# A change to a kernel

A Trainium2 kernel in Tile for eight cores. Each change is traced through the code before it is run; then its result is given, and at the end why.

## The inputs

From the reference program:

~~~python
kernel_name = 'mk_flamingo_gated_d1_seqx_r2_091c78'
~~~

The reference program's inputs, by name, type and shape, before any split over the cores:

~~~text
x: bfloat16 [16, 256, 512]
ctx_1024: bfloat16 [16, 256, 512]
g_xattn: bfloat16 [1]
g_ffn: bfloat16 [1]
L0_xattn_Wq: bfloat16 [512, 512]
L0_xattn_Wk: bfloat16 [512, 512]
L0_xattn_Wv: bfloat16 [512, 512]
L0_xattn_Wo: bfloat16 [512, 512]
L0_xattn_bo: bfloat16 [512]
L0_ffn_router_w: bfloat16 [512, 8]
L0_ffn_w_gate: bfloat16 [8, 512, 256]
L0_ffn_w_up: bfloat16 [8, 512, 256]
L0_ffn_w_down: bfloat16 [8, 256, 512]
L0_ffn_ws_gate: bfloat16 [512, 512]
L0_ffn_ws_up: bfloat16 [512, 512]
L0_ffn_ws_down: bfloat16 [512, 512]
~~~

## The kernel

This version passes the check below.

~~~python
from concourse import mybir, bass
from concourse.libnrt import PhysicalAddress, get_dma_mask_from_physical, logical_to_physical_core_id
from concourse.masks import make_identity
BF = mybir.dt.bfloat16
F32 = mybir.dt.float32
AF = mybir.ActivationFunctionType
ALU = mybir.AluOpType
AX = mybir.AxisListType
SCALE = float(1.0 / (32.0 ** 0.5))
NEG = -1.0e30
def input_shard_spec():
    cores = ("core_a", "core_b", "hbm")
    return {"x": (cores, None, None), "ctx_1024": (cores, None, None)}
def kernel(tc, ins, outs):
    nc = tc.nc
    x, ctx, out = ins["x"], ins["ctx_1024"], outs[0]
    from contextlib import ExitStack
    with ExitStack() as st:
        sb = st.enter_context(tc.sbuf_pool(name="sb", bufs=1))
        wk = st.enter_context(tc.sbuf_pool(name="wk", bufs=2))
        ps = st.enter_context(tc.psum_pool(name="ps", bufs=1))
        dr = st.enter_context(tc.tile_pool(name="dr", bufs=1, space=bass.MemoryType.DRAM))
        def bank(dtype=F32, shape=None, tag="m", bufs=2, name="m"):
            return ps.tile(shape or [128, 512], dtype, tag=tag, bufs=bufs, name=name)
        every = []
        PE = mybir.EngineType.PE
        warm = sb.tile([128, 512], BF, name="warm")
        nc.vector.memset(warm[:], 0.0)
        half = sb.tile([128, 4], F32, name="half")
        nc.vector.memset(half[:], -0.5)
        tdum = sb.tile([128, 1], F32, name="tdum")
        nc.scalar.activation(out=tdum[:], in_=half[:, 0:1], func=AF.Exp)
        ident = sb.tile([128, 128], BF, name="ident")
        make_identity(nc, ident[:])
        maskU = sb.tile([128, 2, 128], BF, name="maskU")
        nc.gpsimd.memset(maskU[:], 0.0)
        nc.gpsimd.affine_select(
            out=maskU[:], in_=maskU[:], pattern=[[0, 2], [-1, 128]], compare_op=ALU.is_ge,
            fill=NEG, base=0, channel_multiplier=1,
        )
        xs = sb.tile([128, 4, 512], BF, name="xs")
        cT = [sb.tile([128, 4, 256], BF, name=f"cT{b}") for b in range(2)]
        xv = x.rearrange("b (t p) d -> p (b t) d", p=128)
        wkq = sb.tile([128, 8, 512], BF, name="wkq", tag="big0")
        wvo = sb.tile([128, 8, 512], BF, name="wvo", tag="big1")
        wT = {"k": wkq[:, 0:4, :], "q": wkq[:, 4:8, :], "v": wvo[:, 0:4, :], "o": wvo[:, 4:8, :]}
        wraw = {"q": sb.tile([128, 2, 512], BF, name="wraw")[:]}
        gx = sb.tile([128, 2], BF, name="gx")
        bo = sb.tile([128, 512], BF, name="bo")
        rw = sb.tile([128, 4, 8], BF, name="rw")
        wsg = sb.tile([128, 4, 512], BF, name="wsg")
        wsu = sb.tile([128, 4, 512], BF, name="wsu")
        wsd = sb.tile([128, 4, 512], BF, name="wsd")
        cflat = ctx.rearrange("b t d -> (b t) d")
        qv = ins["L0_xattn_Wq"].rearrange("(a p) d -> p a d", p=128)
        nc.sync.dma_start(out=xs[:, 0, :], in_=xv[:, 0, :])
        nc.scalar.dma_start(out=xs[:, 1, :], in_=xv[:, 1, :])
        nc.sync.dma_start_transpose(out=wT["k"][:, :, 0:256], in_=ins["L0_xattn_Wk"][0:256, :])
        nc.scalar.dma_start(out=wraw["q"], in_=qv[:, 0:2, :])
        nc.sync.dma_start_transpose(out=cT[0][:], in_=cflat[0:256, :])
        nc.sync.dma_start_transpose(out=wT["k"][:, :, 256:512], in_=ins["L0_xattn_Wk"][256:512, :])
        nc.scalar.dma_start(out=xs[:, 2:4, :], in_=xv[:, 2:4, :])
        nc.sync.dma_start_transpose(out=wT["v"], in_=ins["L0_xattn_Wv"][:, :])
        nc.sync.dma_start_transpose(out=wT["q"][:, :, 256:512], in_=ins["L0_xattn_Wq"][256:512, :])
        nc.sync.dma_start_transpose(out=cT[1][:], in_=cflat[256:512, :])
        nc.sync.dma_start_transpose(out=wT["o"], in_=ins["L0_xattn_Wo"][:, :])
        nc.gpsimd.dma_start(out=gx[:, 0:1], in_=ins["g_xattn"].rearrange("(a o) -> a o", a=1).broadcast_to([128, 1]))
        nc.gpsimd.dma_start(out=gx[:, 1:2], in_=ins["g_ffn"].rearrange("(a o) -> a o", a=1).broadcast_to([128, 1]))
        nc.gpsimd.dma_start(out=rw[:], in_=ins["L0_ffn_router_w"].rearrange("(a p) e -> p a e", p=128))
        nc.gpsimd.dma_start(out=bo[:], in_=ins["L0_xattn_bo"].rearrange("(a o) -> a o", a=1).broadcast_to([128, 512]))
        wg, wu, wd = [], [], []
        for e in range(8):
            g = sb.tile([128, 4, 256], BF, name=f"wg{e}")
            u = sb.tile([128, 4, 256], BF, name=f"wu{e}")
            wg.append(g)
            wu.append(u)
        def load_gu():
            nc.sync.dma_start(out=wsg[:], in_=ins["L0_ffn_ws_gate"].rearrange("(a p) f -> p a f", p=128))
            yield 1
            nc.sync.dma_start(out=wsu[:], in_=ins["L0_ffn_ws_up"].rearrange("(a p) f -> p a f", p=128))
            yield 1
            for e in range(8):
                nc.sync.dma_start(out=wg[e][:], in_=ins["L0_ffn_w_gate"][e].rearrange("(a p) f -> p a f", p=128))
                yield 1
                nc.sync.dma_start(out=wu[e][:], in_=ins["L0_ffn_w_up"][e].rearrange("(a p) f -> p a f", p=128))
                yield 1
        gu_loads = load_gu()
        for e in range(0, 8, 2):
            wd.append(sb.tile([128, 2, 2, 512], BF, name=f"wd{e}"))
        def load_down():
            nc.gpsimd.dma_start(out=wsd[:], in_=ins["L0_ffn_ws_down"].rearrange("(a p) f -> p a f", p=128))
            for e2 in range(4):
                nc.gpsimd.dma_start(
                    out=wd[e2][:], in_=ins["L0_ffn_w_down"][2 * e2 : 2 * e2 + 2].rearrange("e (a p) d -> p e a d", p=128)
                )
        def evac(out_ap, in_ap, eng):
            if eng == "a":
                nc.scalar.copy(out=out_ap, in_=in_ap)
            else:
                nc.vector.tensor_copy(out=out_ap, in_=in_ap)
        def ln_stats(src, name):
            mv = sb.tile([128, 2], F32, name=f"mv{name}")
            bs = wk.tile([128, 6], F32, name="bs")
            nc.vector.bn_stats(out=bs[:], in_=src)
            nc.vector.bn_aggr(out=mv[:], in_=bs[:])
            rs = sb.tile([128, 1], F32, name=f"rs{name}")
            nc.vector.tensor_scalar(out=rs[:], in0=mv[:, 1:2], scalar1=1e-5, scalar2=None, op0=ALU.add)
            nc.gpsimd.tensor_tensor(out=rs[:], in0=rs[:], in1=half[:, 0:1], op=ALU.pow)
            return mv, rs
        def ln_stats2(srcs, name):
            mv = [sb.tile([128, 2], F32, name=f"mv{name}{t}") for t in range(2)]
            rs = [sb.tile([128, 1], F32, name=f"rs{name}{t}") for t in range(2)]
            bs = [wk.tile([128, 6], F32, name="bs") for t in range(2)]
            def first(t):
                nc.vector.bn_stats(out=bs[t][:], in_=srcs[t])
            def aggr(t):
                nc.vector.bn_aggr(out=mv[t][:], in_=bs[t][:])
            def last(t):
                nc.vector.tensor_scalar(out=rs[t][:], in0=mv[t][:, 1:2], scalar1=1e-5, scalar2=None, op0=ALU.add)
                nc.gpsimd.tensor_tensor(out=rs[t][:], in0=rs[t][:], in1=half[:, 0:1], op=ALU.pow)
            return first, aggr, last, list(zip(mv, rs))
        def ln_norm(src, st_, dst):
            mv, rs = st_
            nc.vector.tensor_scalar(
                out=dst, in0=src, scalar1=mv[:, 0:1], scalar2=rs[:, 0:1], op0=ALU.subtract, op1=ALU.mult
            )
        def transpose_tok(src, dst, eng, tags="mm", qs=(0, 1)):
            for q in qs:
                pt = bank(BF, [128, 2, 256], tag=tags[q])
                for k2 in range(2):
                    kd = 2 * q + k2
                    for t in range(2):
                        nc.tensor.transpose(
                            pt[:, k2, t * 128 : (t + 1) * 128], src[:, t, kd * 128 : (kd + 1) * 128], ident[:]
                        )
                evac(dst[q][:], pt[:], eng[q])
        def flip_dma(src, dst):
            for t in range(2):
                nc.sync.dma_start_transpose(out=dst[:, :, t * 128 : (t + 1) * 128], in_=src[:, t, :])
        def transpose_w(n, half_, tag, eng):
            pt = bank(BF, [128, 4, 256], tag=tag)
            for kd in range(4):
                for o in range(2):
                    nc.tensor.transpose(
                        pt[:, kd, o * 128 : (o + 1) * 128], wraw[n][:, 2 * half_ + o, kd * 128 : (kd + 1) * 128], ident[:]
                    )
            dst = wT[n][:, :, half_ * 256 : (half_ + 1) * 256]
            if eng == "b":
                evac(dst[:, 0:2, :], pt[:, 0:2, :], "v")
                evac(dst[:, 2:4, :], pt[:, 2:4, :], "a")
            else:
                evac(dst, pt[:], eng)
            yield 530
        xT = [[sb.tile([128, 2, 256], BF, name=f"xT0_{q}") for q in range(2)], sb.tile([128, 4, 256], BF, name="xT1")]
        heads = {}
        vA = [sb.tile([128, 2, 16, 33], BF, name=f"vA{b}") for b in range(2)]
        xn = sb.tile([128, 4, 512], BF, name="xn", tag="cw1")
        for b in range(2):
            nc.gpsimd.memset(vA[b][:, :, :, 32:33], 1.0)
        def proj_T(n, b, hp, eng, tag="m", split=False):
            n_og = 1 if split else 2
            for g0 in range(2 * hp, 2 * hp + 2, n_og):
                p = bank(F32, [128, n_og, 256], tag=tag)
                dst = sb.tile([128, n_og, 256], BF, name=f"{n}T{b}_{g0}")
                for o2 in range(n_og):
                    og = g0 + o2
                    for kd in range(4):
                        nc.tensor.matmul(
                            p[:, o2, :], lhsT=wT[n][:, kd, og * 128 : (og + 1) * 128],
                            rhs=cT[b][:, kd, :] if n == "k" else half_of(xT[b], kd),
                            start=(kd == 0), stop=(kd == 3),
                        )
                    heads[n, b, og] = dst[:, o2, :]
                    if o2 < n_og - 1:
                        yield 525
                if n == "k":
                    evac(dst[:], p[:], eng)
                elif eng == "a":
                    nc.scalar.mul(out=dst[:], in_=p[:], mul=SCALE)
                else:
                    nc.vector.tensor_scalar(out=dst[:], in0=p[:], scalar1=SCALE, scalar2=None, op0=ALU.mult)
                yield 525
        def proj_v(b, t, eng, tag="m", h0=0, nh=16):
            p = bank(F32, [128, nh * 32], tag=tag)
            for kd in range(4):
                nc.tensor.matmul(
                    p[:], lhsT=cT[b][:, kd, t * 128 : (t + 1) * 128], rhs=wT["v"][:, kd, h0 * 32 : (h0 + nh) * 32],
                    start=(kd == 0), stop=(kd == 3),
                )
                if kd == 1:
                    yield 33 * nh
            evac(vA[b][:, t, h0 : h0 + nh, 0:32], p[:].rearrange("p (h d) -> p h d", h=nh), eng)
            yield 33 * nh
        def half_of(tiles, kd):
            return tiles[kd // 2][:, kd % 2, :] if isinstance(tiles, list) else tiles[:, kd, :]
        def run(g):
            for _ in g:
                pass
        ysb = [sb.tile([128, 2, 512], BF, name=f"ysb{b}") for b in range(2)]
        COLS = (slice(0, 128), slice(128, 384))
        def att_S(u):
            att_S1(u)
            att_max(u, 0)
            att_max(u, 1)
            att_exp(u)
        def att_S1(u):
            b, og, hf = u["id"]
            rs = (2 * hf, 2 * hf + 1)
            S = ps.tile([128, 2, 512], F32, tag="s", bufs=2, name="s")
            for i, r in enumerate(rs):
                nc.tensor.matmul(
                    S[:, i, :].rearrange("p (a k) -> p a k", a=4)[:, 0:3:2, :], lhsT=ident[:], rhs=maskU[:],
                    start=True, stop=False, skip_group_check=True,
                )
            for i, r in enumerate(rs):
                sl = slice(32 * r, 32 * r + 32)
                nc.tensor.matmul(
                    S[:, i, 0:128], lhsT=heads["q", b, og][sl, 0:128], rhs=heads["k", b, og][sl, 0:128],
                    start=False, stop=True, tile_position=(32 * r, 0), skip_group_check=True,
                )
            for i, r in enumerate(rs):
                sl = slice(32 * r, 32 * r + 32)
                nc.tensor.matmul(
                    S[:, i, 128:384], lhsT=heads["q", b, og][sl, 128:256], rhs=heads["k", b, og][sl, 0:256],
                    start=False, stop=True, tile_position=(32 * r, 0), skip_group_check=True,
                )
            u["S"] = S
            u["E"] = wk.tile([128, 2, 384], BF, name="E_", bufs=4)
        def att_max(u, t):
            u["m", t] = wk.tile([128, 2], F32, name=f"m{t}", bufs=3)
            nc.vector.tensor_reduce(
                out=u["m", t][:], in_=u["S"][:, :, COLS[t]], axis=AX.X, op=ALU.max, negate=True
            )
        def att_exp(u):
            for t in range(2):
                for i in range(2):
                    nc.scalar.activation(
                        out=u["E"][:, i, COLS[t]], in_=u["S"][:, i, COLS[t]], func=AF.Exp, bias=u["m", t][:, i : i + 1]
                    )
        def att_T(u, eng):
            u["P"] = wk.tile([128, 2, 384], BF, name="P", bufs=4)
            if eng == "dma":
                nc.sync.dma_start_transpose(
                    out=u["P"][:].rearrange("p h (c q) -> p (h c) q", c=3), in_=u["E"][:].rearrange("p h k -> p (h k)")
                )
                return
            pp = bank(BF, [128, 2, 384], tag="a")
            for i in range(2):
                for k3 in range(3):
                    nc.tensor.transpose(pp[:, i, k3 * 128 : (k3 + 1) * 128], u["E"][:, i, k3 * 128 : (k3 + 1) * 128], ident[:])
            evac(u["P"][:], pp[:], eng)
        def att_V(u, tag="a"):
            b, og, hf = u["id"]
            P = u["P"]
            Y = bank(F32, [128, 2, 2, 33], tag=tag)
            for i in range(2):
                h = og * 4 + 2 * hf + i
                nc.tensor.matmul(Y[:, 0, i, :], lhsT=P[:, i, 0:128], rhs=vA[b][:, 0, h, :], start=True, stop=True)
                nc.tensor.matmul(Y[:, 1, i, :], lhsT=P[:, i, 128:256], rhs=vA[b][:, 0, h, :], start=True, stop=False)
                nc.tensor.matmul(Y[:, 1, i, :], lhsT=P[:, i, 256:384], rhs=vA[b][:, 1, h, :], start=False, stop=True)
            rc = wk.tile([128, 2, 2, 1], F32, name="rc", bufs=3)
            nc.vector.reciprocal(out=rc[:], in_=Y[:, :, :, 32:33])
            nc.vector.tensor_tensor(
                out=ysb[b][:, :, (og * 4 + 2 * hf) * 32 : (og * 4 + 2 * hf + 2) * 32].rearrange("p a (h d) -> p a h d", h=2),
                in0=Y[:, :, :, 0:32], in1=rc[:].broadcast_to([128, 2, 2, 32]), op=ALU.mult,
            )
        tg = sb.tile([128, 2], F32, name="tg")
        xb = sb.tile([128, 4, 512], F32, name="xb", tag="big2")
        tgbo = sb.tile([128, 512], F32, name="tgbo")
        yT = [[sb.tile([128, 2, 256], BF, name=f"yT0_{q}") for q in range(2)], sb.tile([128, 4, 256], BF, name="yT1")]
        x2 = [sb.tile([128, 2, 512], F32, name=f"x2_{b}") for b in range(2)]
        x2n = [sb.tile([128, 2, 512], BF, name=f"x2n{b}") for b in range(2)]
        x2T = [[sb.tile([128, 2, 256], BF, name=f"x2T0_{q}") for q in range(2)], sb.tile([128, 4, 256], BF, name="x2T1")]
        wbc = [None, None]
        def post_steps(b):
            keep = {}
            def flip(src, dst, qs=(0, 1)):
                if b == 0:
                    transpose_tok(src, dst, "vv" if dst is yT[b] else "va", qs=qs)
                else:
                    flip_dma(src, dst)
            def s0(qs=(0, 1)):
                flip(ysb[b], yT[b], qs)
            def s1(t):
                p = bank(tag="ma"[b or t])
                for kd in range(4):
                    nc.tensor.matmul(
                        p[:], lhsT=half_of(yT[b], kd)[:, t * 128 : (t + 1) * 128], rhs=wT["o"][:, kd, :],
                        start=(kd == 0), stop=(kd == 3),
                    )
                nc.vector.scalar_tensor_tensor(
                    out=x2[b][:, t, :], in0=p[:], scalar=tg[:, 0:1], in1=xb[:, 2 * b + t, :], op0=ALU.mult, op1=ALU.add
                )
                if t == 0:
                    keep["f"] = ln_stats2([x2[b][:, k, :] for k in range(2)], f"f{b}")
                first, aggr, last, st_ = keep["f"]
                if t == 0:
                    first(0)
                else:
                    aggr(0)
                    first(1)
                    last(0)
                    aggr(1)
                    last(1)
                    keep[0], keep[1] = st_
            def s1b(ts_=(0, 1)):
                for t in ts_:
                    ln_norm(x2[b][:, t, :], keep[t], x2n[b][:, t, :])
            def s2():
                flip(x2n[b], x2T[b])
            wts = sb.tile([128, 2, 8], BF, name=f"wts{b}")
            def s3():
                lp = bank(F32, [128, 2, 8], tag="a")
                for t in range(2):
                    for kd in range(4):
                        nc.tensor.matmul(
                            lp[:, t, :], lhsT=half_of(x2T[b], kd)[:, t * 128 : (t + 1) * 128], rhs=rw[:, kd, :],
                            start=(kd == 0), stop=(kd == 3),
                        )
                lg = sb.tile([128, 2, 8], F32, name=f"lg{b}")
                nc.vector.tensor_copy(out=lg[:], in_=lp[:])
                srt = sb.tile([128, 2, 8], F32, name=f"srt{b}")
                ew = sb.tile([128, 2, 8], F32, name=f"ew{b}")
                sm = sb.tile([128, 2], F32, name=f"sm{b}")
                for t in range(2):
                    nc.vector.max(out=srt[:, t, :], in_=lg[:, t, :])
                nm = sb.tile([128, 2], F32, name=f"nm{b}")
                nc.vector.tensor_scalar(out=nm[:], in0=srt[:, :, 0], scalar1=-1.0, scalar2=None, op0=ALU.mult)
                for t in range(2):
                    nc.scalar.activation(
                        out=ew[:, t, :], in_=lg[:, t, :], func=AF.Exp, bias=nm[:, t : t + 1], accum_out=sm[:, t : t + 1]
                    )
                keep.update(lg=lg, srt=srt, ew=ew, sm=sm)
            def s3b():
                lg, srt, ew, sm = keep["lg"], keep["srt"], keep["ew"], keep["sm"]
                rsm = sb.tile([128, 2], F32, name=f"rsm{b}")
                nc.vector.reciprocal(out=rsm[:], in_=sm[:])
                for t in range(2):
                    nc.vector.scalar_tensor_tensor(
                        out=ew[:, t, :], in0=lg[:, t, :], scalar=srt[:, t, 5:6], in1=ew[:, t, :], op0=ALU.is_ge, op1=ALU.mult
                    )
                    nc.vector.tensor_scalar(
                        out=wts[:, t, :], in0=ew[:, t, :], scalar1=rsm[:, t : t + 1], scalar2=None, op0=ALU.mult
                    )
                wbc[b] = sb.tile([128, 8, 256], BF, name=f"wbc{b}", tag=f"cw{b}")
            def s4():
                pt = bank(BF, [8, 2, 128], tag="a")
                for t in range(2):
                    nc.tensor.transpose(pt[:, t, :], wts[:, t, :], ident[:])
                wT8 = sb.tile([8, 256], BF, name=f"wT8{b}")
                nc.vector.tensor_copy(out=wT8[:], in_=pt[:].rearrange("e t p -> e (t p)"))
                wd8 = dr.tile([8, 256], BF, name=f"wd8{b}")
                nc.sync.dma_start(out=wd8[:], in_=wT8[:])
                nc.sync.dma_start(
                    out=wbc[b][:].rearrange("p e t -> p (e t)"),
                    in_=wd8[:].rearrange("(o e) t -> o (e t)", o=1).broadcast_to([128, 2048]),
                )
            return s0, s1, s1b, s2, s3, s3b, s4
        hs = [sb.tile([128, 20, 256], BF, name=f"hs{b}", tag=f"big{3 + b}") for b in range(2)]
        def glu(b, k, tanh, own, pool_scale):
            wg_, wu_, f0, dst, e = (wsg, wsu, 256 * k, 2 * k, None) if k < 2 else (wg[k - 2], wu[k - 2], 0, 2 * k, k - 2)
            if own:
                g = bank(F32, [128, 2, 256])[:]
                u = bank(F32, [128, 2, 256])[:]
            else:
                gu = ps.tile([128, 2, 2, 256], F32, tag="s", bufs=2, name="s")
                g, u = gu[:, 0], gu[:, 1]
            def mm(w_, o, ft):
                fs = slice(f0 + ft * 128, f0 + (ft + 1) * 128)
                for kd in range(4):
                    nc.tensor.matmul(o[:, ft, :], lhsT=w_[:, kd, fs], rhs=half_of(x2T[b], kd), start=(kd == 0), stop=(kd == 3))
            s = wk.tile([128, 2, 256], BF, name="s_act", bufs=3)
            def act():
                if tanh:
                    th = wk.tile([128, 2, 256], F32, name="th", bufs=2)
                    nc.scalar.activation(out=th[:], in_=g, func=AF.Tanh, scale=0.5)
                    return th
                nc.scalar.activation(out=s[:], in_=g, func=AF.Silu)
            mm(wg_, g, 0)
            yield 525
            mm(wg_, g, 1)
            if own:
                th = act()
            yield 525
            mm(wu_, u, 0)
            yield 525
            mm(wu_, u, 1)
            if not own:
                th = act()
            if tanh:
                nc.vector.scalar_tensor_tensor(out=s[:], in0=th[:], scalar=1.0, in1=g, op0=ALU.add, op1=ALU.mult)
            sc = 0.5
            h = hs[b][:, dst : dst + 2, :] if e is None else wk.tile([128, 2, 256], BF, name="h", bufs=5)[:]
            if tanh:
                nc.vector.scalar_tensor_tensor(out=h, in0=u, scalar=sc, in1=s[:], op0=ALU.mult, op1=ALU.mult)
            else:
                nc.vector.tensor_tensor(out=h, in0=u, in1=s[:], op=ALU.mult)
            if e is not None:
                for ft in range(2):
                    (nc.gpsimd if pool_scale else nc.vector).tensor_tensor(
                        out=hs[b][:, dst + ft, :], in0=h[:, ft, :], in1=wbc[b][:, e, :], op=ALU.mult
                    )
            yield 525
        oc = [sb.tile([128, 512 if i < 3 else 256], BF, name=f"oc{i}") for i in range(5)]
        every.extend(sb.tile([128, 7, 512], BF, name=f"ev{c}", tag=f"big{c}") for c in range(3))
        PIECES = ((0, 0, 0, 512), (0, 1, 0, 512), (1, 0, 0, 512), (1, 1, 0, 256), (1, 1, 256, 256))
        def down(k):
            b, t, c0, n = PIECES[k]
            p = bank(F32, [128, n])
            ts_ = slice(t * 128, (t + 1) * 128)
            for j in range(20):
                rhs = wsd[:, j, c0 : c0 + n] if j < 4 else wd[(j - 4) // 4][:, (j - 4) // 2 % 2, (j - 4) % 2, c0 : c0 + n]
                nc.tensor.matmul(p[:], lhsT=hs[b][:, j, ts_], rhs=rhs, start=(j == 0), stop=(j == 19))
                if j % 2 == 1 and j < 19:
                    yield n
            nc.vector.scalar_tensor_tensor(
                out=oc[k][:], in0=p[:], scalar=tg[:, 1:2], in1=x2[b][:, t, c0 : c0 + n], op0=ALU.mult, op1=ALU.add
            )
            yield n
        def chain(*gs):
            for g in gs:
                yield from g
        def call(f, *a):
            f(*a)
            yield 500
        def pump(g, ns):
            while ns > 0:
                got = next(g, None)
                if got is None:
                    return
                ns -= got
        ET = mybir.EngineType
        mctx = tc.manual_schedule(engines={ET.PE, ET.DVE, ET.Activation, ET.Pool})
        mctx.__enter__()
        def heat(n):
            wps = bank(tag="a")
            for _ in range(n):
                nc.tensor.matmul(wps[:], lhsT=warm[:, 0:128], rhs=warm[:], start=True, stop=True)
        heat(10)
        ln0 = [ln_stats(xs[:, t, :], f"1_{t}") for t in range(2)]
        run(transpose_w("q", 0, "m", "a"))
        for t in range(2):
            ln_norm(xs[:, t, :], ln0[t], xn[:, t, :])
        transpose_tok(xn[:, 0:2, :], xT[0], "va", "ma")
        heat(2)
        run(proj_T("k", 0, 0, "a", tag="a"))
        run(proj_T("q", 0, 0, "v", split=True))
        units = [{"id": (b, og, hf)} for b in range(2) for og in range(4) for hf in range(2)]
        att_S(units[0])
        att_S(units[1])
        run(proj_T("k", 0, 1, "a"))
        ln1 = [ln_stats(xs[:, t, :], f"1_{t}") for t in (2, 3)]
        mctx.__exit__(None, None, None)
        mctx = tc.manual_schedule(engines={ET.PE, ET.Pool, ET.SP})
        mctx.__enter__()
        nc.scalar.activation(out=tg[:], in_=gx[:], func=AF.Tanh)
        fill = chain(
            proj_v(0, 0, "v"), proj_T("q", 0, 1, "a"), proj_v(0, 1, "v"), proj_T("k", 1, 0, "a"), proj_T("q", 1, 0, "a"),
            proj_T("k", 1, 1, "a"), proj_T("q", 1, 1, "a"), proj_v(1, 0, "a"), proj_v(1, 1, "a"),
        )
        p0 = post_steps(0)
        p1 = post_steps(1)
        moe0 = chain(*[glu(0, k, True, k < 2, True) for k in range(10)])
        BY_PE = (0, 1, 7)
        def t_dma(i):
            att_T(units[i], "dma")
            next(gu_loads, None)
            if i >= 10:
                next(gu_loads, None)
        for i in range(7):
            if i == 0:
                pump(fill, 350)
            if i == 2:
                flip_dma(xn[:, 2:4, :], xT[1])
            att_T(units[i], "va"[i] if i in BY_PE else "dma")
            if i >= 2:
                next(gu_loads, None)
            if i == 1:
                for t in (2, 3):
                    ln_norm(xs[:, t, :], ln1[t - 2], xn[:, t, :])
            att_S(units[i + 2])
            if i == 0:
                pump(fill, 350)
                nc.gpsimd.tensor_scalar(out=tgbo[:], in0=bo[:], scalar1=tg[:, 0:1], scalar2=None, op0=ALU.mult)
                for t in range(4):
                    nc.gpsimd.tensor_tensor(out=xb[:, t, :], in0=xs[:, t, :], in1=tgbo[:], op=ALU.add)
            elif i == 1:
                pump(fill, 2100)
            elif i == 2:
                pump(fill, 1050)
                att_V(units[0])
                att_V(units[1])
            else:
                pump(fill, 350)
                att_V(units[i - 2])
                if i < 6:
                    pump(fill, 350)
        mctx.__exit__(None, None, None)
        mctx = tc.manual_schedule(engines={ET.PE, ET.Pool, ET.SP, ET.DVE})
        mctx.__enter__()
        p0[0]((0,))
        pump(fill, 350)
        att_T(units[7], "a")
        att_S(units[9])
        att_V(units[5])
        att_S1(units[10])
        att_V(units[6])
        att_V(units[7], tag="m")
        att_max(units[10], 0)
        att_max(units[10], 1)
        att_exp(units[10])
        t_dma(8)
        pump(fill, 350)
        p0[0]((1,))
        t_dma(9)
        att_S(units[11])
        p0[1](0)
        p0[1](1)
        t_dma(10)
        p0[2]((0,))
        att_S1(units[12])
        att_max(units[12], 0)
        p0[2]((1,))
        att_max(units[12], 1)
        att_exp(units[12])
        run(fill)
        att_V(units[8])
        t_dma(11)
        att_S1(units[13])
        p0[3]()
        att_max(units[13], 0)
        att_max(units[13], 1)
        att_exp(units[13])
        att_V(units[9])
        mctx.__exit__(None, None, None)
        mctx = tc.manual_schedule(engines={ET.PE, ET.Pool, ET.SP})
        mctx.__enter__()
        for i in range(12, 18):
            if i < 16:
                t_dma(i)
            if i + 2 < 16:
                att_S(units[i + 2])
            pump(moe0, 700)
            att_V(units[i - 2])
            if i < 15:
                p0[i - 8]()
            pump(moe0, 700)
        for _ in gu_loads:
            pass
        p1[0]()
        load_down()
        pump(moe0, 4200)
        p1[1](0)
        p1[1](1)
        rest = chain(moe0, down(0), down(1))
        pump(rest, 5200)
        p1[2]()
        p1[3]()
        pump(rest, 5200)
        p1[4]()
        pump(rest, 1050)
        p1[5]()
        pump(rest, 1050)
        p1[6]()
        run(rest)
        moe1 = chain(*[glu(1, k, False, False, False) for k in range(10)])
        ov = out.rearrange("(r b) (t p) d -> b t p r d", b=2, t=2)
        every.extend(sb.tile([128, 7, 256], BF, name=f"ev{c}") for c in (3, 4))
        with tc.collective(replica_groups=[list(range(8))], shared_outs=[e[:] for e in every], sems=4) as cc:
            def phys(arm, rank):
                first = arm.logical - arm.logical % 8
                return logical_to_physical_core_id(first + rank, arm.node_id_4, trn_type="TRN2")
            def piece(k, r0, r1):
                b, t, c0, n = PIECES[k]
                return ov[b, t][:, r0:r1, c0 : c0 + n]
            def ship(sem, ks):
                for k in ks:
                    nc.scalar.dma_start(out=piece(k, 0, 1), in_=oc[k][:])
                dsts = [every[k][:] for k in ks]
                for arm in tc.SwitchCoreId([ET.Pool, ET.SP], n=256):
                    rank = arm.logical % 8
                    root = phys(arm, 0)
                    if rank == 0:
                        cc.wait_entry_barrier(synchronizes=dsts)
                        total = sum(
                            bin(get_dma_mask_from_physical(phys(arm, r), root)).count("1") for r in range(1, 8)
                        )
                        cc.wait_inc(cc.sems[sem], total * len(ks), acquire=dsts)
                        for k in ks:
                            nc.sync.dma_start(out=piece(k, 1, 8), in_=every[k][:])
                    else:
                        pa = PhysicalAddress.from_phys(root, node_id=arm.node_id_4)
                        for k in ks:
                            cc.remote_dma(
                                every[k][:, rank - 1, :], oc[k][:], remote_sem=cc.sems[sem],
                                pid=pa.pnc, routing_id=pa.rid,
                                dma_engine_mask=get_dma_mask_from_physical(int(arm.pa.phys), root),
                            )
            pump(moe1, 4200)
            ship(0, [0, 1])
            run(moe1)
            run(down(2))
            ship(1, [2])
            run(down(3))
            ship(2, [3])
            run(down(4))
            ship(3, [4])
        mctx.__exit__(None, None, None)
~~~

## The check

Each version is built for the chip and then run in the instruction-level simulator with its race detector on. The run must end, and the outputs must be finite and agree with the reference within bounds. A version can fail by a data race, a semaphore race, a deadlock, NaN or inf, wrong values, a read of memory that it has not written, or a refusal by the build. The simulator fills memory that was never written with NaN and refuses most reads of bytes that still belong to an earlier tile. Tile gives a tile its slot at its first write; tiles of one tag take their slots in the order in which the code first writes them, while other ready work may be reordered; a deadlock over slots is found when the kernel is built. The race detector takes semaphore waits and drains, with what follows from them, as order. Queue order serves between TensorE's matmuls and transposes, except in the row-tile case below; on another engine it does not order a compute instruction's write after an earlier compute instruction's read, whatever the distance. It also counts as data races, when nothing orders them, two engines on one PSUM bank and 32-partition quadrant, reads included; two matmuls from different row tiles of one tiling mode into one bank and quadrant; and two Pool instructions in which different Q7 cores both read or both write the same 16 partitions, the cores being counted from each operand's start partition. A wait on an engine's compute instruction covers its earlier compute instructions. Most reads of SBUF or PSUM bytes last written under another tensor's name are refused, padding included.

## Change 1, to the kernel above

~~~diff
--- before.py
+++ after.py
@@ -456,7 +456,7 @@
         nc.scalar.activation(out=tg[:], in_=gx[:], func=AF.Tanh)
         fill = chain(
             proj_v(0, 0, "v"), proj_T("q", 0, 1, "a"), proj_v(0, 1, "v"), proj_T("k", 1, 0, "a"), proj_T("q", 1, 0, "a"),
-            proj_T("k", 1, 1, "a"), proj_T("q", 1, 1, "a"), proj_v(1, 0, "a"), proj_v(1, 1, "a"),
+            proj_T("k", 1, 1, "a"), proj_v(1, 0, "a"), proj_T("q", 1, 1, "a"), proj_v(1, 1, "a"),
         )
         p0 = post_steps(0)
         p1 = post_steps(1)
@@ -491,9 +491,10 @@
                 att_V(units[0])
                 att_V(units[1])
             else:
-                pump(fill, 350)
+                if i < 6:
+                    pump(fill, 350)
                 att_V(units[i - 2])
-                if i < 6:
+                if i < 5:
                     pump(fill, 350)
         mctx.__exit__(None, None, None)
         mctx = tc.manual_schedule(engines={ET.PE, ET.Pool, ET.SP, ET.DVE})
@@ -517,16 +518,16 @@
         p0[1](0)
         p0[1](1)
         t_dma(10)
+        run(fill)
         p0[2]((0,))
         att_S1(units[12])
         att_max(units[12], 0)
         p0[2]((1,))
         att_max(units[12], 1)
         att_exp(units[12])
-        run(fill)
+        att_S1(units[13])
         att_V(units[8])
         t_dma(11)
-        att_S1(units[13])
         p0[3]()
         att_max(units[13], 0)
         att_max(units[13], 1)
@@ -536,15 +537,17 @@
         mctx = tc.manual_schedule(engines={ET.PE, ET.Pool, ET.SP})
         mctx.__enter__()
         for i in range(12, 18):
+            if i in (12, 13):
+                p0[i - 8]()
+            pump(moe0, 700)
+            if i == 13:
+                p0[6]()
             if i < 16:
                 t_dma(i)
             if i + 2 < 16:
                 att_S(units[i + 2])
             pump(moe0, 700)
             att_V(units[i - 2])
-            if i < 15:
-                p0[i - 8]()
-            pump(moe0, 700)
         for _ in gu_loads:
             pass
         p1[0]()
~~~

### Trace

1. The hunks, in order.
   - Hunk 1 swaps `proj_T("q", 1, 1, "a")` and `proj_v(1, 0, "a")` in `fill`. It touches PSUM tag "m", `heads["q",1,2..3]` and `vA[1][:,0]`.
   - Hunk 2 drops one `pump(fill, 350)` at i=5 and the one at i=6.
   - Hunk 3 moves `run(fill)` before `p0[2]((0,))`, and `att_S1(units[13])` before `att_V(units[8])` (tag "s").
   - Hunk 4 moves `p0[4]`, `p0[5]` and `p0[6]` toward the front of trips 12 and 13, and one pump toward the front of every trip (tags "a", "m", "s"; `wbc[0]`; SP DMAs).

2. `fill` has nine generators of two yields each, 525 or 528. pump(350) takes one step, 1050 two, 2100 four. New numbering: 1-2 v(0,0), 3-4 q(0,1), 5-6 v(0,1), 7-8 k(1,0), 9-10 q(1,0), 11-12 k(1,1), 13-14 v(1,0), 15-16 q(1,1), 17-18 v(1,1).
   Trips: i=0 takes 1-2, i=1 takes 3-6, i=2 takes 7-8, i=3 takes 9-10, i=4 takes 11-12, i=5 takes 13, i=6 none. After `p0[0]((0,))` comes 14, after `t_dma(8)` comes 15, and `run(fill)` takes 16-18.

3. Is any head read before its evacuation is written? `att_S(units[8])` at i=6 is (1,0,0): k ended at step 8, q at 10. Units 9 to 11 need og 0 or 1 only, from the same tiles. `att_S1(units[12])` is (1,2,0): k at step 12, q at 16, and `run(fill)` now stands above it. Unit 13 likewise. `att_V(units[8])` reads `vA[1]`, completed by steps 14 and 18. Nothing is read early.

4. Can a half-finished "m" tile deadlock the two slots? Step 13 leaves v(1,0) open while att_V uses "a"; `p0[0]((0,))` takes the other "m" slot, then step 14 closes it. Step 15 leaves q(1,1) open across `p0[0]((1,))` and `p0[1](0)`, both "m". The second of these takes the slot freed when DVE evacuates the first, an evacuation that needs nothing from q(1,1). Slots come from a free pool, so PE reaches step 16. Closed, and steps 16-18 evacuate on ScalarE, which has no manual order here.

5. Does the early S13 block? Tag "s" has two slots: S12 follows S10, S13 follows S11. S11 is released by `att_exp(units[11])`, whose maxima sit in `att_S(units[11])`, earlier on the manual DVE order. On DVE the order is norm, max12, norm, max12, V8, `p0[3]`, max13; on PE S12, S13, V8, `p0[3]`, V9. No DVE entry before V8 needs anything later on PE. E13 is only written by `att_exp`; its four-slot predecessor E9 was read by `t_dma(9)`. Closed.

6. Trips 12 to 17. pump(700) takes two steps, since 700-525 leaves 175. i=12: `p0[4]`, glu steps 1-2, S14, 3-4, V10. i=13: `p0[5]`, 5-6, `p0[6]`, S15, 7-8, V11. i=14: 9-10, 11-12, V12. Last, i=17: 21-24, V15. The total is 24, as before the change, so the later pumps meet the same state.

7. Is `wbc[0]` used before it is written? The first expert is k=2, whose scaling is in step 12, at i=14. `wbc[b] = sb.tile(` runs in `p0[5]` and the broadcast DMA in `p0[6]`, both at i=13. Closed.

8. Are weights loaded in time? Loads: 5 from i=2..6, then 1, 1, 2, 2 from t_dma(8..11), eleven before trip 12. That covers `wsg`, `wsu` and up to wg4; k=2 needs wg0 and wu0. By the end of trip 15 all eighteen are issued, and trip 17 reaches only k=5 (wg3).

9. Slots in these trips: glu k<2 holds both "m" slots; s3, s4 and att_V all use "a", so nothing waits for "m". glu k=2 opens "s" at i=14, after S15 at i=13, so S never waits behind an open `gu`. SP order puts the two s4 DMAs before `t_dma(13)`; they need the PE transposes after glu step 6, whose inputs come from s3 and s3b. V10, ahead on PE, needs only P10. No cycle. P13 reuses P9's slot, and V9 is earlier; P15 reuses P11's, and V11 is at i=13.

10. Does the s4 DRAM round trip race? The Trainium skill's DMA page says a dependent DMA must wait on the first one's completion semaphore. `wd8` is a pool tile, so that wait is generated from the write and the read of `wd8`. No raw semaphore line changes.

11. No operand, engine or tile size is new. The riskiest access is `att_S1(units[12])` reading q(1,1), closed by `run(fill)` standing before it; next is the "s" slot of S13, closed by exp11. The forecast is a pass.

Verdict before the run: it passes the check (chance of passing: 90 in 100).

### Result

The version passed the check.

## Why change 1 passed

A near version read memory that it had not written, or went out of bounds:

~~~text
concourse.bass_interp.WorkerFailure: Worker process crashed during simulation: 1 (exit code 1), 2 (exit code 1), 3 (exit code 1), 4 (exit code 1), 5 (exit code 1), 6 (exit code 1), 7 (exit code 1), 8 (exit code 1)
Worker 1 raised RuntimeError: Attempt to read data for sbuf tensor wbc0_979 (id: 188) accessed memory that's uninitialized
(The other workers' errors are in this exception's `raised`, and on stderr.)
~~~

From that version to this one:

~~~diff
--- before.py
+++ after.py
@@ -538,7 +538,9 @@
         mctx.__enter__()
         for i in range(12, 18):
-            if i == 12:
-                p0[4]()
+            if i in (12, 13):
+                p0[i - 8]()
             pump(moe0, 700)
+            if i == 13:
+                p0[6]()
             if i < 16:
                 t_dma(i)
@@ -547,6 +549,4 @@
             pump(moe0, 700)
             att_V(units[i - 2])
-            if i in (13, 14):
-                p0[i - 8]()
         for _ in gu_loads:
             pass
~~~

The change moves `p0[4]`, `p0[5]` and `p0[6]`, and they must stay ahead of their first consumer. That is the expert scaling `in1=wbc[b][:, e, :]`, which first occurs in glu k=2. Each glu has four yields and `pump(moe0, 700)` takes two, so trips 12, 13 and 14 take steps 1-4, 5-8 and 9-12. The scaling runs in step 12, in trip 14's second pump. Here `if i == 13:` followed by `p0[6]()` places the broadcast into `wbc[0]` after step 6, so the write is traced before the read and Tile orders the read after it.

The near version ran `p0[5]` and `p0[6]` from `if i in (13, 14):`, after both pumps and `att_V`. `p0[6]` thus came after step 12. The tile object already existed, created by `p0[5]` in trip 13, so the code traced without a Python error. The Pool scaling then read a buffer whose only writer came later in the code, and the message names it: `wbc0_979`, "uninitialized".

The deciding rule comes from the code's order, confirmed by the message: a read gets a dependency only on writes traced before it.

The `run(fill)` and `att_S1(units[13])` moves also hold. `heads["q",1,3]` and `heads["q",1,2]` are complete at step 16 of `fill`, before `att_S1(units[12])`.

On a chip. No chip run of this version is shown, and a pass in the simulator leaves that open.

The trace in hindsight. Step 7 decided the case: it placed the first expert scaling in glu step 12 at i=14 and the broadcast of `wbc[0]` in `p0[6]` at i=13. A recount agrees: four yields per glu, four steps per trip, k=2 on steps 9-12. The final step named `att_S1(units[12])` as the riskiest access, while the near version failed on `wbc0`, which step 7 had already closed. The pass also settles the slot questions of steps 4, 5 and 9: the build found no cycle on tags "m", "s" or "a". No step rested on left-out lines.

To carry over. When producer calls are moved among pumps of a generator, count which yield holds the first read and check that the call writing the buffer, rather than the one creating the tile, is traced before that yield.
